# A change to a kernel

A Trainium2 kernel in raw Bass. Each change is traced through the code before it is run; then its result is given, and at the end why.

## The inputs

From the reference program:

~~~python
kernel_name = 'mk_adj_resnorm_d2_adj_r2_a782b7'
_drawn_inputs = setup_inputs
def setup_inputs(seed: int=0):
    np.random.seed(seed)
    _w = jnp.asarray
    def _rec_inputs():
        import jax
        import jax.numpy as jnp
        _gk = jax.random.key(seed)
        x = -0.0002928 + 1 * jax.random.normal(jax.random.fold_in(_gk, 1), (2048, 512), jnp.float32)
        _a = jax.random.bernoulli(jax.random.fold_in(_gk, 2), 0.00390625, (2048, 2048))
        _af = _a.astype(jnp.float32)
        adj = _af
        return (x, adj)
    x, adj = _rec_inputs()
    def _L0_gnn_setup():
        import jax, jax.numpy as jnp
        import numpy as np
        N = 2048
        D_IN = 512
        H = 16
        DH = D_IN // H
        ALPHA = 0.2
        MASK_VAL = -65500.0
        key = jax.random.key(seed)
        ks = jax.random.split(key, 7)
        x = jax.random.normal(ks[0], (N, D_IN), dtype=jnp.float32)
        adj = jax.random.randint(ks[1], (N, N), 0, 2).astype(jnp.float32)
        s = 1.0 / np.sqrt(D_IN)
        W_seq = jax.random.normal(ks[2], (D_IN, D_IN), dtype=jnp.float32) * s
        a1 = jax.random.normal(ks[3], (DH,), dtype=jnp.float32) / np.sqrt(DH)
        a2 = jax.random.normal(ks[4], (DH,), dtype=jnp.float32) / np.sqrt(DH)
        W_out = jax.random.normal(ks[5], (D_IN, D_IN), dtype=jnp.float32) * s
        b_out = jax.random.normal(ks[6], (D_IN,), dtype=jnp.float32) * 0.01
        return {'x': x, 'adj': adj, 'W_seq': W_seq, 'a1': a1, 'a2': a2, 'W_out': W_out, 'b_out': b_out}
    _L0_gnn_all = _L0_gnn_setup()
    _L0_gnn_in = {k: v for k, v in _L0_gnn_all.items() if k in ('W_seq', 'a1', 'a2', 'W_out', 'b_out')}
    del _L0_gnn_all
    def _L1_gnn_setup():
        import jax, jax.numpy as jnp
        import numpy as np
        N = 4096
        D = 512
        def adjacent_mat(adj):
            adj = adj + jnp.eye(adj.shape[0], dtype=adj.dtype)
            deg = jnp.sum(adj, axis=1)
            dinv = jnp.where(deg > 0, deg ** (-0.5), 0.0).astype(adj.dtype)
            return dinv[:, None] * adj * dinv[None, :]
        key = jax.random.key(seed)
        k1, k2 = jax.random.split(key)
        x = jax.random.normal(k1, (N, D), dtype=jnp.float32)
        Coefficient2 = 1e-08 * jnp.ones((N, N), dtype=jnp.float32)
        A = jax.random.uniform(k2, (N, N), dtype=jnp.float32)
        return {'x': x, 'Coefficient2': Coefficient2, 'A': A}
    _L1_gnn_all = _L1_gnn_setup()
    _L1_gnn_in = {k: v for k, v in _L1_gnn_all.items() if k in ()}
    del _L1_gnn_all
    return {'x': x, 'adj': adj, 'L0_gnn_W_seq': _L0_gnn_in['W_seq'], 'L0_gnn_a1': _L0_gnn_in['a1'], 'L0_gnn_a2': _L0_gnn_in['a2'], 'L0_gnn_W_out': _L0_gnn_in['W_out'], 'L0_gnn_b_out': _L0_gnn_in['b_out']}
def setup_inputs(seed=0):
    import zlib
    import numpy as np
    out = dict(_drawn_inputs(seed))
    spreads = {}
    factors = {}
    for name, (base, spread) in spreads.items():
        noise = np.random.default_rng([zlib.crc32(name.encode()), seed]).standard_normal(out[name].shape)
        drawn = base * np.exp(spread * noise) if base else spread * noise
        out[name] = jnp.asarray(drawn.astype(out[name].dtype))
    for name, factor in factors.items():
        out[name] = (out[name] * factor).astype(out[name].dtype)
    return out
~~~

## The kernel

This version passes the check below. Parts that the changes do not touch are left out, as marked.

~~~python
import concourse.bass as bass
from concourse import mybir
from contextlib import ExitStack
N, D, H = 2048, 512, 16
P = 128
NB = N // P
KB = D // P
DH = D // H
C = DH + 1
CH = 512
IPB = 2
NG = NB // IPB
VC = 2 * C
# ... lines 14 to 22 stand in the diff
ALPHA = 0.2
fp32 = mybir.dt.float32
fp16 = mybir.dt.float16
fp8 = mybir.dt.float8e4
u8 = mybir.dt.uint8
i8 = mybir.dt.int8
u32 = mybir.dt.uint32
ALU = mybir.AluOpType
# ... lines 31 to 46 stand in the diff
            return ctx.enter_context(nc.sbuf_tensor(name, shape, dt))
# ... lines 48 to 53 stand in the diff
        seq = sb("seq", [P, NB, H, C], fp32)
        rows = sb("rows", [P, 2, N], fp32)
        vals = sb("vals", [P, 2, NB, 3 * VC], fp16)
        R = sb("R", [P, NB, 2, C], fp32)
        Nm = sb("Nm", [P, NB, C], fp32)
        Wt = sb("Wt", [P, NB, C], fp32)
        bias = sb("bias", [P, D], fp32)
        up = sb("up", [P, NB, H], fp32)
        bcol = sb("bcol", [P, NB, H], fp32)
        negb = sb("negb", [P, NB, H], fp32)
        vv = sb("vv", [P, 2, NB, H], fp32)
        ident = sb("ident", [P, P], fp32)
# ... lines 66 to 70 left out
        cfac = sb("cfac", [P, 3], fp32)
        bmax = sb("bmax", [P, H], fp32)
        bmaxp = sb("bmaxp", [P, H], fp32)
        rsum = sb("rsum", [P, NB], fp32)
        empty = sb("empty", [P, NB], fp32)
# ... lines 76 to 78 left out
        dinv = sb("dinv", [P, NB], fp32)
        stats = sb("stats", [P, 2, 6], fp32)
# ... lines 81 to 95 stand in the diff
        r16 = big[:, 32 * K:64 * K].bitcast(fp16).rearrange("p (b s n) -> p b s n", b=NB, s=2)
        WO = big[:, 32 * K:40 * K].bitcast(fp32).rearrange("p (k n) -> p k n", k=KB)
        rf = rows[:, :, :].rearrange("p s n -> p (s n)")
        t1 = rf[:, 0:2048].rearrange("p (s n) -> p s n", s=4)
        t2 = rf[:, 2048:3072].rearrange("p (s n) -> p s n", s=2)
        t3 = rf[:, 3072:4096].rearrange("p (s n) -> p s n", s=2)
        vf = vals[:, :, :, :].rearrange("p s b c -> p (s b c)")[:, 0:6 * K].bitcast(fp32)
        hT = vf[:, 0:1024].rearrange("p (s k n) -> p s k n", s=2, k=KB)
        xres = vf[:, 1024:2048].rearrange("p (s n) -> p s n", s=2)
        o_sb = vf[:, 2048:3072].rearrange("p (s n) -> p s n", s=2)
        hid = seq[:, :, :, :].rearrange("p b h c -> p b (h c)")[:, :, 0:D]
        x1 = hid
        s_steps, s_rest = s_schedule()
        pb = [ctx.enter_context(nc.psum_tensor(f"pb{k}", [P, CH], fp32)) for k in range(8)]
# ... lines 110 to 123 stand in the diff
        ab_ok = sem("ab_ok")
        g_ok = sem("g_ok")
        g_done = sem("g_done")
        emp = sem("emp")
        adjm_ok = sem("adjm_ok")
        adj_turned = sem("adj_turned")
        adjT_act = sem("adjT_act")
        adjT_dve = sem("adjT_dve")
        s_turned = sem("s_turned")
        s_ok = sem("s_ok")
        arow_mm = sem("arow_mm")
        arow_ok = sem("arow_ok")
        arow_out = sem("arow_out")
        prep = sem("prep")
        bmax_p = sem("bmax_p")
        bmax_ok = sem("bmax_ok")
        e_in = sem("e_in")
        e_ok = sem("e_ok")
        scal_ok = sem("scal_ok")
        rows_in = [sem(f"rows_in{k}") for k in range(2)]
# ... lines 144 to 146 left out
        built = sem("built")
        vals_ok = sem("vals_ok")
        group_done = sem("group_done")
        low_ok = sem("low_ok")
        banks_free = sem("banks_free")
        r_free = sem("r_free")
# ... lines 153 to 156 left out
        h_turned = sem("h_turned")
        hT_ok = sem("hT_ok")
# ... lines 159 to 166 stand in the diff
        mv_ok = sem("mv_ok")
        var_ok = sem("var_ok")
# ... lines 169 to 178 left out
        out_done = [sem(f"out_done{k}") for k in range(2)]
        block = ctx.enter_context(nc.Block())
# ... lines 181 to 207 stand in the diff
                    sp.wait_ge(masked, hp * (2 * NB) + NB * (k + 1))
                    sp.dma_start(rows[:, k, :], a_dram[bass.ds(h + 2, 1), :].broadcast_to((P, N)))\
                      .then_inc(rows_in[k], 16)
            sp.wait_ge(group_done, NG * H)
            sp.dma_start(WO, w_out.rearrange("(k p) n -> p k n", p=P)).then_inc(wo_in, 16)
# ... lines 213 to 219 stand in the diff
                sp.dma_start(out_v[b], o_sb[:, b % 2, :]).then_inc(out_done[b % 2], 16)
            for k in range(2):
                sp.wait_ge(out_done[k], 16 * NB // 2)
        @block.gpsimd
        def _(pool):
            pool.memset(ident[:, :], 0.0).then_inc(consts, 1)
            pool.memset(cneg1[:, :], -1.0).then_inc(consts, 1)
            for k, value in enumerate((1.0, LOW, -1.0)):
                pool.memset(cfac[:, k:k + 1], value).then_inc(consts, 1)
            pool.memset(chalf[:, :], -0.5).then_inc(consts, 1)
# ... lines 230 to 341 stand in the diff
            act.activation(up[:, :, :], Wt[:, :, 0:H], ACT.Exp, scale=ALPHA - 1.0).then_inc(e_ok, 1)
            def compare(slot, t, h):
                act.activation(masks[:, slot, t, :].bitcast(i8), rows[:, 1 - slot, :], ACT.Sign,
                               bias=negb[:, t, bass.ds(h, 1)], scale=-1.0).then_inc(act_masked, 1)
            def lows(n, g):
                act.wait_ge(group_done, n + (NG + 1))
                act.wait_ge(banks_free, n + 7)
# ... lines 349 to 358 stand in the diff
                if not last:
                    act.wait_ge(rows_in[(k + 1) % 2], next_rows)
                    act.wait_ge(group_done, n + NG)
                for t in range(NACT):
                    if not last:
                        compare(k, t, h + 1)
# ... lines 365 to 369 left out
            head(H - 2, NG * (H - 2), 0, 16 * (H // 2), False)
            head(H - 1, NG * (H - 1), 1, 0, True)
            def turn(b):
                act.wait_ge(h_turned, b + 1)
                if b >= 2:
                    act.wait_ge(o_mm, b - 1)
# ... lines 376 to 383 stand in the diff
            act.wait_ge(fin, 3 * H)
            turn(0)
# ... lines 386 to 392 left out
            def lowsum(n):
# ... lines 394 to 396 left out
                act.activation(t2[:, n % 2, :], pb[2 * (n % 4) + 1][:, :], ACT.Copy, scale=1.0 / LOW)\
# ... lines 398 to 400 left out
                lowpart(NB + b, r16[:, b, 1, :])
            for b in range(NB):
# ... lines 403 to 428 stand in the diff
                                pb[5][:, :].rearrange("p (j n) -> p j n", j=4),
                                saturate=False).then_inc(adjT_dve, 1)
            def s_out(n, r, c, bank):
                dve.wait_ge(s_turned, n + 1)
# ... lines 433 to 482 stand in the diff
            dve.sem_inc(banks_free, 8)
            def own_compare(slot, t, h):
                dve.tensor_scalar(masks[:, slot, t, :], rows[:, 1 - slot, :], negb[:, t, bass.ds(h, 1)],
                                  ONE8, ALU.is_gt, ALU.mult).then_inc(dve_cmp, 1)
            def cut(slot, t):
# ... lines 488 to 498 left out
            def take(n, g, head_no):
                if g == 0:
                    dve.wait_ge(r_free, head_no)
# ... lines 502 to 510 left out
            def head(h, hn, n, k, next_rows, acts, cmps, last):
                if not last:
                    dve.wait_ge(rows_in[(k + 1) % 2], next_rows)
                    dve.wait_ge(group_done, n + NG)
# ... lines 515 to 519 left out
            with dve.Fori(0, H // 2 - 1) as hp:
                head(hp * 2, hp * 2 + 1, hp * (2 * NG), 0, hp * 16 + 16,
                     hp * (2 * NACT) + NACT0, hp * (2 * NDVE) + NDVE0, False)
                head(hp * 2 + 1, hp * 2 + 2, hp * (2 * NG) + NG, 1, hp * 16 + 32,
                     hp * (2 * NACT) + (NACT0 + NACT), hp * (2 * NDVE) + (NDVE0 + NDVE), False)
            head(H - 2, H - 1, NG * (H - 2), 0, 16 * (H // 2), NACT0 + NACT * (H - 2),
                 NDVE0 + NDVE * (H - 2), False)
            head(H - 1, H, NG * (H - 1), 1, 0, 0, 0, True)
# ... lines 528 to 537 stand in the diff
                dve.wait_ge(st_ok, n + 1)
                if n >= 4:
# ... lines 540 to 551 stand in the diff
                dve.tensor_scalar(dst, src, scal, None, ALU.mult).then_inc(hi_ok, 1)
                dve.wait_ge(hi_ok, n + 1)
                if n >= 2:
                    dve.wait_ge(part_ok, n - 1)
                dve.scalar_tensor_tensor(t3[:, n % 2, :], src, scal, dst, ALU.mult, ALU.subtract)\
                   .then_inc(lo32_ok, 1)
            def norm(b):
                dve.wait_ge(rstd_ok, b + 1)
                dve.tensor_scalar(x1[:, b, :], t1[:, b % 4, :], mv[:, b % 4, 0:1], rstd[:, b % 4:b % 4 + 1],
                                  ALU.subtract, ALU.mult).then_inc(x1_ok, 1)
# ... lines 562 to 565 left out
            dve.wait_ge(prep, 4)
# ... lines 567 to 581 left out
            def scale_out(b):
# ... lines 583 to 586 left out
                dve.tensor_scalar(o_sb[:, b % 2, :], t1[:, n % 4, :], mv[:, n % 4, 0:1],
                                  rstd[:, n % 4:n % 4 + 1], ALU.subtract, ALU.mult).then_inc(o_ok, 1)
            for b in range(NB):
                total(NB + b)
                t = t1[:, (NB + b) % 4, :]
                dve.scalar_tensor_tensor(t, t, full[:, b:b + 1], x1[:, b, :], ALU.mult, ALU.add).then_inc(p2_y, 1)
# ... lines 593 to 596 left out
            scale_out(NB - 1)
        @block.tensor
# ... lines 599 to 633 stand in the diff
            def turn_s(n, r, c, bank, ring):
                if n >= ring:
                    pe.wait_ge(s_ok, n - ring + 1)
                for j in range(4):
                    last = pe.matmul(bank[:, j * P:(j + 1) * P],
# ... lines 639 to 690 stand in the diff
                slot = 1 - k
                pe.wait_ge(vals_ok, hn)
                pe.wait_ge(masked, tiles)
                for g in range(NG):
                    pe.wait_ge(banks_free, n + (g + 1))
                    gate(pb[g], k)
                    for i in range(IPB):
                        ib = IPB * g + i
                        o = pb[g][:, i * GC:(i + 1) * GC]
                        for jb in range(NB):
                            pe.matmul(o, masks[:, slot, jb, ib * P:(ib + 1) * P].bitcast(fp8),
                                      vals[:, k, jb, 0:GC], start=(jb == 0), stop=False)
                        for jb in range(NB):
# ... lines 704 to 710 stand in the diff
            pe.wait_ge(wo_in, 16)
            pe.wait_ge(fin, 3 * H)
            def turn_h(b):
                if b >= 2:
                    pe.wait_ge(hT_ok, b - 1)
                for k in range(KB):
                    last = pe.transpose(pb[b % 2][:, k * P:(k + 1) * P], hid[:, b, k * P:(k + 1) * P], ident[:, :])
                last.then_inc(h_turned, 1)
            turn_h(0)
            for b in range(NB):
# ... lines 721 to 723 left out
                if b >= 2:
                    pe.wait_ge(t_ok, b - 1)
                for k in range(KB):
                    last = pe.matmul(pb[2 + b % 2][:, :], hT[:, b % 2, k, :], WO[:, k, :],
                                     start=(k == 0), stop=(k == KB - 1))
                last.then_inc(o_mm, 1)
            def product(n, left, right, ready):
                b = n % NB
                for s in range(2):
                    for jb in range(NB):
                        if n % NB == 0 and s == 0:
                            pe.wait_ge(part_ok, ready + jb + 1)
                        last = pe.matmul(pb[2 * (n % 4) + s][:, :], left[:, jb, b * P:(b + 1) * P].bitcast(fp8),
                                         right[:, jb, s, :], start=(jb == 0), stop=(jb == NB - 1))
                last.then_inc(p2_mm, 1)
            pe.wait_ge(t_ok, NB)
# ... lines 740 to 747 left out
def kernel(**inputs):
# ... lines 749 to 753 left out
    arrays, args = {}, []
    for name in _INS:
        a = _np.ascontiguousarray(inputs[name])
# ... lines 757 to 762 stand in the diff
~~~

## The check

Each version is built for the chip and then run in the instruction-level simulator with its race detector on. The run must end, and the outputs must be finite and agree with the reference within bounds. A version can fail by a data race, a semaphore race, a deadlock, NaN or inf, wrong values, a read of memory that it has not written, or a refusal by the build. The simulator fills memory that was never written with NaN and refuses most reads of bytes that still belong to an earlier tile. The race detector takes semaphore waits and drains, with what follows from them, as order. Queue order serves between TensorE's matmuls and transposes, except in the row-tile case below; on another engine it does not order a compute instruction's write after an earlier compute instruction's read, whatever the distance. It also counts as data races, when nothing orders them, two engines on one PSUM bank and 32-partition quadrant, reads included; two matmuls from different row tiles of one tiling mode into one bank and quadrant; and two Pool instructions in which different Q7 cores both read or both write the same 16 partitions, the cores being counted from each operand's start partition. A wait on an engine's compute instruction covers its earlier compute instructions. Most reads of SBUF or PSUM bytes last written under another tensor's name are refused, padding included.

## Change 1, to the kernel above

~~~diff
--- before.py
+++ after.py
@@ -14,9 +14,8 @@
 GC = 2 * VC
 NACT = 9
 NDVE = NB - NACT
-NACT0 = 12
+NACT0 = 9
 NDVE0 = NB - NACT0
-SPS = 5
 LOW = 2.0 ** 11
 VSCALE = 64.0
 EPS = 1e-5
@@ -31,16 +30,21 @@
 ACT = mybir.ActivationFunctionType
 AX = mybir.AxisListType
 ONE8 = 56.0
+SPS = 6
+Q = 4
+FIRST = 2
+TURNS = [[]] * FIRST + [[0, 1], [2], [3, 4], [5], [6, 7], [8], [9, 10], [11], [12, 13], [14], [15]]
+TURNED = list(TURNS)
+TURNS += [[]] * (NB - len(TURNS))
 def s_schedule():
-    waiting, steps = [], []
+    waiting, steps, have = [], [], 0
     for b in range(NB):
-        waiting += [(r, c) for r in range(b) for c in range(NB // 4)
-                    if max(r, 4 * c + 3) == b - 1]
-        steps.append(waiting[:SPS])
-        waiting = waiting[SPS:]
-    waiting += [(r, c) for r in range(NB) for c in range(NB // 4) if max(r, 4 * c + 3) == NB - 1]
+        new = have + (len(TURNS[b - 1]) if b else 0)
+        waiting += [(r, c) for r in range(new) for c in range(NB // 4) if have <= max(r, 4 * c + 3) < new]
+        steps.append(([w for w in waiting[:SPS]], new))
+        waiting, have = waiting[SPS:], new
     return steps, waiting
-def build(nc, x, adj, w_seq, a1, a2, w_out, b_out, out):
+def build(nc, x, x_turned, adj, w_seq, a1, a2, w_out, b_out, out):
     ctx = ExitStack()
     with ctx:
         def sb(name, shape, dt):
@@ -48,6 +52,7 @@
         def sem(name):
             return ctx.enter_context(nc.semaphore(name))
         K = 1024
+        NST = 3
         adjT = sb("adjT", [P, NB, N], u8)
         S8 = sb("S8", [P, NB, N], u8)
         big = sb("big", [P, 64 * K], u8)
@@ -81,15 +86,14 @@
         mv = sb("mv", [P, 4, 2], fp32)
         rstd = sb("rstd", [P, 4], fp32)
         G8 = big[:, 0:32 * K].rearrange("p (b n) -> p b n", b=NB)
-        stage = big[:, 32 * K:48 * K].bitcast(fp32).rearrange("p (s n) -> p s n", s=2)
-        adjm = big[:, 48 * K:52 * K].rearrange("p (s n) -> p s n", s=2)
-        xs = big[:, 52 * K:56 * K].bitcast(fp32).rearrange("p (s n) -> p s n", s=2)
-        xT = big[:, 56 * K:62 * K].bitcast(fp32).rearrange("p (s k n) -> p s k n", s=3, k=KB)
-        wab = big[:, 62 * K:62 * K + 512].bitcast(fp32).rearrange("p (k n) -> p k n", k=KB)
-        a12 = big[:, 63 * K:63 * K + 256].bitcast(fp32).rearrange("p (s n) -> p s n", s=2)
+        stage = big[:, 32 * K:56 * K].bitcast(fp32).rearrange("p (s n) -> p s n", s=NST)
+        adjm = big[:, 56 * K:60 * K].rearrange("p (s n) -> p s n", s=2)
+        wab = big[:, 60 * K:60 * K + 512].bitcast(fp32).rearrange("p (k n) -> p k n", k=KB)
+        a12 = big[:, 61 * K:61 * K + 256].bitcast(fp32).rearrange("p (s n) -> p s n", s=2)
+        xT = seq[:, :, :, :].rearrange("p b h c -> p b (h c)")[:, :, 0:D].rearrange("p b (k i) -> p b k i", k=KB)
         W = vals[:, :, :, :].rearrange("p s b c -> p (s b c)")[:, 0:4 * K].bitcast(fp32)\
             .rearrange("p (k n) -> p k n", k=KB)
-        wtmp = rows[:, 0, :].rearrange("p (k n) -> p k n", k=KB)
+        wtmp = rows[:, :, :].rearrange("p s (k n) -> p s k n", k=KB)
         arow = rows[0:H, 1, :]
         masks = big[:, :].rearrange("p (s b n) -> p s b n", s=2, b=NB)
         z16 = big[:, 0:32 * K].bitcast(fp16).rearrange("p (b s n) -> p b s n", b=NB, s=2)
@@ -110,14 +114,13 @@
         a_dram = nc.dram_tensor("a_rows", (H, N), fp32, kind="Internal").ap()
         w_in = sem("w_in")
         bias_in = sem("bias_in")
-        x_in = [sem(f"x_in{k}") for k in range(2)]
-        adj_in = [sem(f"adj_in{k}") for k in range(2)]
+        x_in = [sem(f"x_in{k}") for k in range(4)]
+        adj_in = [sem(f"adj_in{k}") for k in range(NST)]
         consts = sem("consts")
         ones_in = sem("ones_in")
         wmul = sem("wmul")
+        wmul1 = sem("wmul1")
         wab_ok = sem("wab_ok")
-        x_turned = sem("x_turned")
-        xT_ok = sem("xT_ok")
         seq_mm = sem("seq_mm")
         seq_ok = sem("seq_ok")
         ab_mm = sem("ab_mm")
@@ -159,8 +162,8 @@
         o_mm = sem("o_mm")
         xres_in = [sem(f"xres_in{k}") for k in range(2)]
         t_ok = sem("t_ok")
-        m_ok = sem("m_ok")
         ex_ok = sem("ex_ok")
+        less1 = sem("less1")
         elu_ok = sem("elu_ok")
         res_ok = sem("res_ok")
         st_ok = sem("st_ok")
@@ -181,27 +184,31 @@
         adj_v = adj.rearrange("(b p) n -> b p n", p=P)
         x_v = x.rearrange("(b p) n -> b p n", p=P)
         out_v = out.rearrange("(b p) n -> b p n", p=P)
+        def times_a(engine, s, done):
+            engine.tensor_tensor(wtmp[:, s, :, :].rearrange("p k (h d) -> p (k h) d", d=DH),
+                                 W.rearrange("p k (h d) -> p (k h) d", d=DH),
+                                 a12[:, s, :].unsqueeze(1).broadcast_to((P, KB * H, DH)),
+                                 ALU.mult).then_inc(done, 1)
         @block.sync
         def _(sp):
-            sp.dma_start(xs[:, 0, :], x_v[0]).then_inc(x_in[0], 16)
             sp.dma_start(W, w_seq.rearrange("(k p) n -> p k n", p=P)).then_inc(w_in, 16)
             sp.dma_start(a12[:, 0, :], a1.rearrange("(o d) -> o d", o=1).broadcast_to((P, DH))).then_inc(w_in, 16)
             sp.dma_start(a12[:, 1, :], a2.rearrange("(o d) -> o d", o=1).broadcast_to((P, DH))).then_inc(w_in, 16)
-            sp.dma_start(xs[:, 1, :], x_v[1]).then_inc(x_in[1], 16)
-            for b in range(NB):
-                if b >= 2:
-                    sp.wait_ge(g_ok, b - 1)
-                    sp.wait_ge(adjm_ok, b - 1)
-                sp.dma_start(stage[:, b % 2, :], adj_v[b]).then_inc(adj_in[b % 2], 16)
-                if b + 2 < NB:
-                    sp.wait_ge(x_turned, b + 1)
-                    sp.dma_start(xs[:, b % 2, :], x_v[b + 2]).then_inc(x_in[b % 2], 16)
+            for q in range(4):
+                sp.dma_start(xT[:, 4 * q:4 * q + 4, :, :].rearrange("p b k i -> p b (k i)"),
+                             x_turned[:, 4 * q:4 * q + 4, :]).then_inc(x_in[q], 16)
+            for b in range(NB):
+                if b >= NST:
+                    sp.wait_ge(g_ok, b - NST + 1)
+                    sp.wait_ge(adjm_ok, b - NST + 1)
+                sp.dma_start(stage[:, b % NST, :], adj_v[b]).then_inc(adj_in[b % NST], 16)
+                if b == NST + 1:
+                    sp.wait_ge(arow_ok, 4)
+                    sp.dma_start(a_dram, arow).then_inc(arow_out, 16)
+                    sp.wait_ge(arow_out, 16)
+                    for h in range(2):
+                        sp.dma_start(rows[:, h, :], a_dram[h:h + 1, :].broadcast_to((P, N))).then_inc(rows_in[h], 16)
             sp.dma_start(bias[:, :], b_out.rearrange("(o d) -> o d", o=1).broadcast_to((P, D))).then_inc(bias_in, 16)
-            sp.wait_ge(arow_ok, 4)
-            sp.dma_start(a_dram, arow).then_inc(arow_out, 16)
-            sp.wait_ge(arow_out, 16)
-            for h in range(2):
-                sp.dma_start(rows[:, h, :], a_dram[h:h + 1, :].broadcast_to((P, N))).then_inc(rows_in[h], 16)
             with sp.Fori(0, (H - 2) // 2) as hp:
                 for k in range(2):
                     h = hp * 2 + k
@@ -213,7 +220,7 @@
             sp.wait_ge(group_done, NG * (H + 1))
             for b in range(NB):
                 if b >= 2:
-                    sp.wait_ge(res_ok, b - 1)
+                    sp.wait_ge(elu_ok, b - 1)
                 sp.dma_start(xres[:, b % 2, :], x_v[b]).then_inc(xres_in[b % 2], 16)
             for b in range(NB):
                 sp.wait_ge(o_ok, b + 1)
@@ -230,112 +237,112 @@
             pool.wait_ge(consts, 1)
             pool.affine_select(out=ident[:, :], in_=ident[:, :], compare_op=ALU.not_equal, fill=1.0,
                                base=0, pattern=[[-1, P]], channel_multiplier=1).then_inc(consts, 1)
-            for b in range(NB):
+            pool.wait_ge(w_in, 48)
+            times_a(pool, 0, wmul1)
+            def fill(b):
                 pool.wait_ge(emp, b + 1)
-                pool.wait_ge(adj_in[b % 2], 16 * (b // 2 + 1))
+                pool.wait_ge(adj_in[b % NST], 16 * (b // NST + 1))
                 if b >= 2:
                     pool.wait_ge(adj_turned, 4 * (b - 1))
-                pool.tensor_scalar(adjm[:, b % 2, :], stage[:, b % 2, :], empty[:, b:b + 1], ONE8,
+                pool.tensor_scalar(adjm[:, b % 2, :], stage[:, b % NST, :], empty[:, b:b + 1], ONE8,
                                    ALU.add, ALU.mult).then_inc(adjm_ok, 1)
+            fill(0)
+            fill(1)
             pool.wait_ge(bmax_p, 1)
             pool.partition_all_reduce(bmax[:, :], bmaxp[:, :], P, bass.bass_isa.ReduceOp.max).then_inc(bmax_ok, 1)
-            def factor(k, columns):
-                return cfac[:, k:k + 1].unsqueeze(1).broadcast_to((P, NB, columns))
-            def build(h, before, done):
-                pool.wait_ge(group_done, done)
-                n = before
-                out_slot = vals[:, build.slot, :, :]
+            for b in range(2, NB):
+                fill(b)
+            def factor(k, blocks, columns):
+                return cfac[:, k:k + 1].unsqueeze(1).broadcast_to((P, blocks, columns))
+            def build(h, before, slot, j0, j1, last):
+                n, nb = before, j1 - j0
+                w, dst = Wt[:, j0:j1, :], vals[:, slot, j0:j1, :]
                 for kind in range(2):
                     c0 = 0 if kind == 0 else 2 * VC
                     if kind == 1:
                         pool.wait_ge(built, n)
-                    pool.tensor_tensor(Wt[:, :, :], seq[:, :, bass.ds(h, 1), :],
-                                       vv[:, kind, :, bass.ds(h, 1)].broadcast_to((P, NB, C)),
+                    pool.tensor_tensor(w, seq[:, j0:j1, bass.ds(h, 1), :],
+                                       vv[:, kind, j0:j1, bass.ds(h, 1)].broadcast_to((P, nb, C)),
                                        ALU.mult).then_inc(built, 1)
                     pool.wait_ge(built, n + 1)
-                    pool.tensor_tensor(out_slot[:, :, c0:c0 + C], Wt[:, :, :], factor(0, C),
-                                       ALU.mult).then_inc(built, 1)
+                    pool.tensor_tensor(dst[:, :, c0:c0 + C], w, factor(0, nb, C), ALU.mult).then_inc(built, 1)
                     pool.wait_ge(built, n + 2)
-                    pool.tensor_tensor(Wt[:, :, :], Wt[:, :, :], out_slot[:, :, c0:c0 + C],
-                                       ALU.subtract).then_inc(built, 1)
+                    pool.tensor_tensor(w, w, dst[:, :, c0:c0 + C], ALU.subtract).then_inc(built, 1)
                     pool.wait_ge(built, n + 3)
-                    pool.tensor_tensor(out_slot[:, :, c0 + C:c0 + VC], Wt[:, :, :], factor(1, C),
-                                       ALU.mult).then_inc(built, 1)
+                    pool.tensor_tensor(dst[:, :, c0 + C:c0 + VC], w, factor(1, nb, C), ALU.mult).then_inc(built, 1)
                     n = n + 4
                 pool.wait_ge(built, n)
-                pool.tensor_tensor(out_slot[:, :, VC:2 * VC], out_slot[:, :, 2 * VC:3 * VC], factor(2, VC),
-                                   ALU.mult).then_inc(vals_ok, 1)
-            def finish(h, groups, before):
+                pool.tensor_tensor(dst[:, :, VC:2 * VC], dst[:, :, 2 * VC:3 * VC], factor(2, nb, VC),
+                                   ALU.mult).then_inc(vals_ok if last else built, 1)
+            def finish(h, groups, before, frees):
                 pool.wait_ge(banks_free, groups)
                 pool.tensor_tensor(R[:, :, 1, :], R[:, :, 1, :],
                                    up[:, :, bass.ds(h, 1)].broadcast_to((P, NB, C)), ALU.mult).then_inc(fin, 1)
                 pool.wait_ge(fin, before + 1)
                 pool.tensor_tensor(Nm[:, :, :], R[:, :, 0, :], R[:, :, 1, :], ALU.add).then_inc(r_free, 1)
-                pool.wait_ge(r_free, finish.r)
+                pool.wait_ge(r_free, frees)
                 pool.tensor_tensor(recip[:, :], Nm[:, :, DH], cneg1[:, :], ALU.pow).then_inc(fin, 1)
                 pool.wait_ge(fin, before + 2)
                 pool.tensor_tensor(hid[:, :, bass.ds(h * DH, DH)], Nm[:, :, 0:DH],
                                    recip[:, :].unsqueeze(2).broadcast_to((P, NB, DH)), ALU.mult).then_inc(fin, 1)
             pool.sem_inc(r_free, 1)
-            pool.wait_ge(seq_ok, NB)
-            pool.wait_ge(ones_in, 1)
             pool.wait_ge(scal_ok, 1)
-            pool.wait_ge(consts, 7)
-            build.slot = 0
-            build(0, 0, NG)
+            for q in range(Q):
+                j0, j1 = q * NB // Q, (q + 1) * NB // Q
+                pool.wait_ge(seq_ok, j1)
+                pool.memset(seq[:, j0:j1, :, DH:C], 1.0).then_inc(ones_in, 1)
+                pool.wait_ge(ones_in, q + 1)
+                build(0, 9 * q, 0, j0, j1, q == Q - 1)
+            b0 = 9 * Q - 1
             with pool.Fori(0, H // 2 - 1) as hp:
                 for k in range(2):
-                    build.slot = (k + 1) % 2
                     pool.wait_ge(vals_ok, hp * 2 + (k + 1))
-                    build(hp * 2 + (k + 1), hp * 16 + 8 * (k + 1), hp * (2 * NG) + NG * (k + 1))
-                    finish.r = hp * 2 + (k + 2)
-                    finish(hp * 2 + k, hp * (2 * NG) + (8 + NG * (k + 1)), hp * 6 + 3 * k)
+                    pool.wait_ge(group_done, hp * (2 * NG) + NG * (k + 1))
+                    build(hp * 2 + (k + 1), hp * 16 + (b0 + 8 * k), (k + 1) % 2, 0, NB, True)
+                    finish(hp * 2 + k, hp * (2 * NG) + (8 + NG * (k + 1)), hp * 6 + 3 * k, hp * 2 + (k + 2))
             for h in (H - 2, H - 1):
                 if h == H - 2:
-                    build.slot = 1
                     pool.wait_ge(vals_ok, H - 1)
-                    build(H - 1, 8 * (H - 1), NG * (H - 1))
-                finish.r = h + 2
-                finish(h, 8 + NG * (h + 1), 3 * h)
+                    pool.wait_ge(group_done, NG * (H - 1))
+                    build(H - 1, b0 + 8 * (H - 2), 1, 0, NB, True)
+                finish(h, 8 + NG * (h + 1), 3 * h, h + 2)
             pool.wait_ge(deg_r, 1)
             pool.tensor_tensor(dinv[:, :], deg[:, :], chalf[:, :], ALU.pow).then_inc(deg_ok, 1)
+            def less_one(b):
+                pool.wait_ge(xres_in[b % 2], 16 * (b // 2 + 1))
+                pool.tensor_scalar(xres[:, b % 2, :], xres[:, b % 2, :], -1.0, 1.0, ALU.add, ALU.mult).then_inc(less1, 1)
+            less_one(0)
+            less_one(1)
             for n in range(2 * NB):
                 s = n % 4
+                if 2 <= n + 1 < NB:
+                    less_one(n + 1)
                 pool.wait_ge(mv_ok, n + 1)
                 pool.tensor_scalar(rstd[:, s:s + 1], mv[:, s, 1:2], 1.0, EPS, ALU.mult, ALU.add).then_inc(var_ok, 1)
                 pool.wait_ge(var_ok, n + 1)
                 pool.tensor_tensor(rstd[:, s:s + 1], rstd[:, s:s + 1], chalf[:, 0:1], ALU.pow).then_inc(rstd_ok, 1)
         @block.scalar
         def _(act):
-            def xt_out(b):
-                act.wait_ge(x_turned, b + 1)
-                if b >= 3:
-                    act.wait_ge(ab_mm, b - 2)
-                act.activation(xT[:, b % 3, :, :], pb[0][:, :].rearrange("p (k n) -> p k n", k=KB),
-                               ACT.Copy).then_inc(xT_ok, 1)
+            def halve(b):
+                act.wait_ge(adj_in[b % NST], 16 * (b // NST + 1))
+                act.activation(G8[:, b, :].bitcast(fp8), stage[:, b % NST, :], ACT.Copy, scale=0.5,
+                               accum_out=rsum[:, b:b + 1], saturate=False).then_inc(g_ok, 1)
             def adjt_out(b, c):
                 act.wait_ge(adj_turned, 4 * b + c + 1)
                 act.activation(adjT[:, 4 * c:4 * c + 4, b * P:(b + 1) * P].bitcast(fp8),
-                               pb[4 + c % 2][:, :].rearrange("p (j n) -> p j n", j=4),
+                               pb[2 + c][:, :].rearrange("p (j n) -> p j n", j=4),
                                ACT.Copy, saturate=False).then_inc(adjT_act, 1)
-            xt_out(0)
-            for b in range(NB):
-                if b + 1 < NB:
-                    xt_out(b + 1)
-                act.wait_ge(adj_in[b % 2], 16 * (b // 2 + 1))
-                act.activation(G8[:, b, :].bitcast(fp8), stage[:, b % 2, :], ACT.Copy, scale=0.5,
-                               accum_out=rsum[:, b:b + 1], saturate=False).then_inc(g_ok, 1)
-                if b >= 1:
-                    for c in range(3):
-                        adjt_out(b - 1, c)
+            def seq_out(b):
                 act.wait_ge(seq_mm, b + 1)
-                act.activation(seq[:, b, :, 0:DH], pb[1 + b % 2][:, :].rearrange("p (h d) -> p h d", h=H),
+                act.activation(seq[:, b, :, 0:DH], pb[b % 2][:, :].rearrange("p (h d) -> p h d", h=H),
                                ACT.Copy).then_inc(seq_ok, 1)
             for c in range(4):
                 act.wait_ge(arow_mm, c + 1)
-                act.activation(arow[:, c * CH:(c + 1) * CH], pb[c][0:H, :], ACT.Copy).then_inc(arow_ok, 1)
-            for c in range(3):
-                adjt_out(NB - 1, c)
+                act.activation(arow[:, c * CH:(c + 1) * CH], pb[4 + c][0:H, :], ACT.Copy).then_inc(arow_ok, 1)
+            halve(0)
+            halve(1)
+            for b in range(FIRST):
+                seq_out(b)
             act.wait_ge(e_in, 1)
             act.activation(vv[:, 0, :, :], bcol[:, :, :], ACT.Exp).then_inc(e_ok, 1)
             act.activation(vv[:, 1, :, :], bcol[:, :, :], ACT.Exp, scale=ALPHA).then_inc(e_ok, 1)
@@ -349,10 +356,27 @@
                 act.activation(low[:, g % 2], pb[g][:, 0:IPB * GC].rearrange(
                     "p (i k s c) -> p i k s c", i=IPB, k=2, s=2)[:, :, :, 1, :], ACT.Copy,
                     scale=1.0 / LOW).then_inc(low_ok, 1)
-            act.wait_ge(adjm_ok, NB)
-            act.wait_ge(adj_turned, 4 * NB)
-            act.wait_ge(rows_in[0], 16)
-            for t in range(NACT0):
+            halved, compared = 2, 0
+            for b in range(FIRST, NB):
+                for a in TURNS[b]:
+                    for c in range(3):
+                        adjt_out(a, c)
+                    if halved < NB:
+                        halve(halved)
+                        halved += 1
+                if halved < NB and len(TURNS[b]) < 2 and halved <= TURNS[b + 1][-1]:
+                    halve(halved)
+                    halved += 1
+                seq_out(b)
+                if b >= len(TURNED):
+                    if compared == 0:
+                        act.wait_ge(adjm_ok, NB)
+                        act.wait_ge(adj_turned, 4 * NB)
+                        act.wait_ge(rows_in[0], 16)
+                    for _ in range(3):
+                        compare(1, compared, 0)
+                        compared += 1
+            for t in range(compared, NACT0):
                 compare(1, t, 0)
             act.wait_ge(s_ok, 4 * NB)
             def head(h, n, k, next_rows, last):
@@ -376,8 +400,10 @@
                 act.activation(hT[:, b % 2, :, :], pb[b % 2][:, :].rearrange("p (k n) -> p k n", k=KB),
                                ACT.Copy).then_inc(hT_ok, 1)
             def expo(b):
-                act.wait_ge(m_ok, b + 1)
-                act.activation(t2[:, b % 2, :], t2[:, b % 2, :], ACT.Exp).then_inc(ex_ok, 1)
+                act.wait_ge(t_ok, b + 1)
+                if b >= 2:
+                    act.wait_ge(res_ok, b - 1)
+                act.activation(t2[:, b % 2, :], t1[:, b % 4, :], ACT.Exp).then_inc(ex_ok, 1)
             def lowpart(n, dst):
                 act.wait_ge(lo32_ok, n + 1)
                 act.activation(dst, t3[:, n % 2, :], ACT.Copy, scale=LOW).then_inc(part_ok, 1)
@@ -403,26 +429,42 @@
                 lowsum(NB + b)
         @block.vector
         def _(dve):
-            dve.memset(seq[:, :, :, DH:C], 1.0).then_inc(ones_in, 1)
+            dve.wait_ge(w_in, 48)
+            times_a(dve, 1, wmul)
+            for s, product in ((1, wmul), (0, wmul1)):
+                dve.wait_ge(product, 1)
+                dve.tensor_reduce(wab[:, :, s * H:(s + 1) * H],
+                                  wtmp[:, s, :, :].rearrange("p k (h d) -> p k h d", d=DH),
+                                  axis=AX.X, op=ALU.add).then_inc(wab_ok, 1)
             dve.wait_ge(consts, 7)
             dve.tensor_copy(ident8[:, :], ident[:, :], saturate=False).then_inc(consts, 1)
-            dve.wait_ge(w_in, 48)
-            for s in range(2):
-                if s:
-                    dve.wait_ge(wab_ok, 1)
-                dve.tensor_tensor(wtmp.rearrange("p k (h d) -> p (k h) d", d=DH),
-                                  W.rearrange("p k (h d) -> p (k h) d", d=DH),
-                                  a12[:, s, :].unsqueeze(1).broadcast_to((P, KB * H, DH)),
-                                  ALU.mult).then_inc(wmul, 1)
-                dve.wait_ge(wmul, s + 1)
-                dve.tensor_reduce(wab[:, :, s * H:(s + 1) * H],
-                                  wtmp.rearrange("p k (h d) -> p k h d", d=DH),
-                                  axis=AX.X, op=ALU.add).then_inc(wab_ok, 1)
             dve.wait_ge(consts, 8)
-            def ab_out(b):
-                dve.wait_ge(ab_mm, b + 1)
-                dve.tensor_copy(up[:, b, :], pb[3][:, 0:H]).then_inc(ab_ok, 1)
-                dve.tensor_copy(bcol[:, b, :], pb[3][:, H:2 * H]).then_inc(ab_ok, 1)
+            ab_v = pb[2][:, :].rearrange("p (b s h) -> p b s h", s=2, h=H)
+            dve.wait_ge(ab_mm, 1)
+            dve.tensor_copy(up[:, :, :], ab_v[:, :, 0, :]).then_inc(ab_ok, 1)
+            dve.tensor_copy(bcol[:, :, :], ab_v[:, :, 1, :]).then_inc(ab_ok, 1)
+            dve.wait_ge(ab_ok, 2)
+            dve.tensor_reduce(bmaxp[:, :], bcol[:, :, :].rearrange("p b h -> p h b"), axis=AX.X,
+                              op=ALU.max).then_inc(bmax_p, 1)
+            dve.tensor_scalar(negb[:, :, :], bcol[:, :, :], -1.0, None, ALU.mult).then_inc(prep, 1)
+            def halved(b):
+                dve.wait_ge(g_ok, b + 1)
+                dve.tensor_scalar(empty[:, b:b + 1], rsum[:, b:b + 1], 0.0, None, ALU.is_equal).then_inc(emp, 1)
+                dve.scalar_tensor_tensor(G8[:, b, b * P:(b + 1) * P].bitcast(fp8), ident[:, :], 0.5,
+                                         G8[:, b, b * P:(b + 1) * P].bitcast(fp8),
+                                         ALU.mult, ALU.add, saturate=False).then_inc(g_done, 1)
+            halved(0)
+            halved(1)
+            dve.wait_ge(bmax_ok, 1)
+            bm = bmax[:, :].unsqueeze(1).broadcast_to((P, NB, H))
+            dve.wait_ge(prep, 1)
+            dve.tensor_tensor(bcol[:, :, :], bcol[:, :, :], bm, ALU.subtract).then_inc(prep, 1)
+            dve.tensor_tensor(Wt[:, :, 0:H], up[:, :, :], bm, ALU.add).then_inc(prep, 1)
+            dve.wait_ge(arow_mm, 4)
+            dve.wait_ge(prep, 3)
+            dve.tensor_scalar(Wt[:, :, 0:H], Wt[:, :, 0:H], 0.0, None, ALU.max).then_inc(e_in, 1)
+            dve.wait_ge(e_ok, 3)
+            dve.tensor_scalar(vv[:, :, :, :], vv[:, :, :, :], VSCALE, None, ALU.mult).then_inc(scal_ok, 1)
             def adjt_out(b):
                 dve.wait_ge(adj_turned, 4 * b + 4)
                 dve.tensor_copy(adjT[:, 12:16, b * P:(b + 1) * P].bitcast(fp8),
@@ -433,50 +475,29 @@
                 dve.scalar_tensor_tensor(S8[:, r, c * CH:(c + 1) * CH].bitcast(fp8), bank[:, :], 1.0,
                                          G8[:, r, c * CH:(c + 1) * CH].bitcast(fp8), ALU.mult, ALU.add,
                                          accum_out=degp[:, r, c:c + 1], saturate=False).then_inc(s_ok, 1)
-            n = 0
-            for b in range(NB):
-                dve.wait_ge(g_ok, b + 1)
-                dve.tensor_scalar(empty[:, b:b + 1], rsum[:, b:b + 1], 0.0, None, ALU.is_equal).then_inc(emp, 1)
-                dve.scalar_tensor_tensor(G8[:, b, b * P:(b + 1) * P].bitcast(fp8), ident[:, :], 0.5,
-                                         G8[:, b, b * P:(b + 1) * P].bitcast(fp8),
-                                         ALU.mult, ALU.add, saturate=False).then_inc(g_done, 1)
-                todo = list(s_steps[b])
-                for k in range(4):
-                    if todo:
-                        if n == 0:
-                            dve.wait_ge(g_done, NB // 4)
-                        elif b:
-                            dve.wait_ge(g_done, b)
-                        s_out(n, *todo.pop(0), pb[6 + n % 2])
-                        n += 1
-                if b >= 1:
-                    adjt_out(b - 1)
-                    ab_out(b - 1)
-                for r, c in todo:
-                    s_out(n, r, c, pb[6 + n % 2])
-                    n += 1
-            ab_out(NB - 1)
-            dve.wait_ge(ab_ok, 2 * NB)
-            dve.tensor_reduce(bmaxp[:, :], bcol[:, :, :].rearrange("p b h -> p h b"), axis=AX.X,
-                              op=ALU.max).then_inc(bmax_p, 1)
-            dve.tensor_scalar(negb[:, :, :], bcol[:, :, :], -1.0, None, ALU.mult).then_inc(prep, 1)
+            n, half = 0, 2
+            for b in range(FIRST, NB):
+                todo, have = s_steps[b]
+                todo = list(todo)
+                if todo:
+                    dve.wait_ge(g_done, have)
+                for m in range(max(2, len(TURNS[b]))):
+                    for _ in range(3):
+                        if todo:
+                            s_out(n, *todo.pop(0), pb[6 + n % 2])
+                            n += 1
+                    if m < len(TURNS[b]):
+                        adjt_out(TURNS[b][m])
+                        if half < NB:
+                            halved(half)
+                            half += 1
+                if half < NB and len(TURNS[b]) < 2 and half <= TURNS[b + 1][-1]:
+                    halved(half)
+                    half += 1
             dve.wait_ge(emp, NB)
             dve.tensor_scalar(full[:, :], empty[:, :], -1.0, 1.0, ALU.mult, ALU.add).then_inc(prep, 1)
-            adjt_out(NB - 1)
-            dve.wait_ge(bmax_ok, 1)
-            bm = bmax[:, :].unsqueeze(1).broadcast_to((P, NB, H))
-            dve.wait_ge(prep, 2)
-            dve.tensor_tensor(bcol[:, :, :], bcol[:, :, :], bm, ALU.subtract).then_inc(prep, 1)
-            dve.tensor_tensor(Wt[:, :, 0:H], up[:, :, :], bm, ALU.add).then_inc(prep, 1)
-            dve.wait_ge(arow_mm, 4)
-            dve.wait_ge(prep, 4)
-            dve.tensor_scalar(Wt[:, :, 0:H], Wt[:, :, 0:H], 0.0, None, ALU.max).then_inc(e_in, 1)
-            dve.wait_ge(g_done, NB)
-            for m, (r, c) in enumerate(s_rest):
-                if m == 4:
-                    dve.wait_ge(e_ok, 3)
-                    dve.tensor_scalar(vv[:, :, :, :], vv[:, :, :, :], VSCALE, None, ALU.mult).then_inc(scal_ok, 1)
-                s_out(n, r, c, pb[4 + n % 4])
+            for r, c in s_rest:
+                s_out(n, r, c, pb[6 + n % 2])
                 n += 1
             dve.wait_ge(s_ok, 4 * NB)
             dve.tensor_reduce(deg[:, :], degp[:, :, :], axis=AX.X, op=ALU.add).then_inc(deg_r, 1)
@@ -528,10 +549,6 @@
             def lin(b):
                 dve.wait_ge(o_mm, b + 1)
                 dve.tensor_tensor(t1[:, b % 4, :], pb[2 + b % 2][:, :], bias[:, :], ALU.add).then_inc(t_ok, 1)
-                dve.wait_ge(t_ok, b + 1)
-                if b >= 2:
-                    dve.wait_ge(elu_ok, b - 1)
-                dve.tensor_scalar(t2[:, b % 2, :], t1[:, b % 4, :], 0.0, None, ALU.min).then_inc(m_ok, 1)
             def stat(n, src):
                 dve.wait_ge(mv_ok, n)
                 dve.bn_stats(stats[:, n % 2, :], src).then_inc(st_ok, 1)
@@ -540,12 +557,12 @@
                     dve.wait_ge(rstd_ok, n - 3)
                 dve.bn_aggr(mv[:, n % 4, :], stats[:, n % 2, :]).then_inc(mv_ok, 1)
             def elu(b):
-                t = t1[:, b % 4, :]
+                t, e = t1[:, b % 4, :], t2[:, b % 2, :]
                 dve.wait_ge(ex_ok, b + 1)
-                dve.scalar_tensor_tensor(t, t, 0.0, t2[:, b % 2, :], ALU.max, ALU.add).then_inc(elu_ok, 1)
+                dve.wait_ge(less1, b + 1)
+                dve.scalar_tensor_tensor(e, e, 1.0, xres[:, b % 2, :], ALU.min, ALU.add).then_inc(elu_ok, 1)
                 dve.wait_ge(elu_ok, b + 1)
-                dve.wait_ge(xres_in[b % 2], 16 * (b // 2 + 1))
-                dve.scalar_tensor_tensor(t, t, -1.0, xres[:, b % 2, :], ALU.add, ALU.add).then_inc(res_ok, 1)
+                dve.scalar_tensor_tensor(t, t, 0.0, e, ALU.max, ALU.add).then_inc(res_ok, 1)
                 dve.wait_ge(res_ok, b + 1)
                 stat(b, t)
             def parts(n, src, scal, dst):
@@ -599,35 +616,25 @@
         def _(pe):
             i8m = ident8[:, :]
             pe.sem_inc(group_done, NG)
-            pe.wait_ge(consts, 8)
-            def turn_x(b):
-                pe.wait_ge(x_in[b % 2], 16 * (b // 2 + 1))
-                if b >= 1:
-                    pe.wait_ge(xT_ok, b)
-                for k in range(KB):
-                    last = pe.transpose(pb[0][:, k * P:(k + 1) * P], xs[:, b % 2, k * P:(k + 1) * P], ident[:, :])
-                last.then_inc(x_turned, 1)
-            def ab(b):
-                if b == 0:
-                    pe.wait_ge(wab_ok, 2)
-                if b >= 1:
-                    pe.wait_ge(ab_ok, 2 * b)
-                for k in range(KB):
-                    last = pe.matmul(pb[3][:, 0:2 * H], xT[:, b % 3, k, :],
-                                     wab[:, k, :], start=(k == 0), stop=(k == KB - 1))
-                last.then_inc(ab_mm, 1)
+            def project(b, k):
+                if k == 0 and b % 4 == 0:
+                    pe.wait_ge(x_in[b // 4], 16)
+                if k == 0 and b >= 2:
+                    pe.wait_ge(seq_ok, b - 1)
+                last = pe.matmul(pb[b % 2][:, :], xT[:, b, k, :], W[:, k, :], start=(k == 0), stop=(k == KB - 1))
+                if k == KB - 1:
+                    last.then_inc(seq_mm, 1)
             def turn_adj(b, c):
                 if c == 0:
                     pe.wait_ge(adjm_ok, b + 1)
-                if c >= 2:
-                    pe.wait_ge(adjT_act, 3 * b + c - 1)
-                elif b >= 1 and c == 0:
-                    pe.wait_ge(adjT_act, 3 * b)
-                elif b >= 1:
-                    pe.wait_ge(adjT_dve, b)
+                if b >= 1:
+                    if c < 3:
+                        pe.wait_ge(adjT_act, 3 * (b - 1) + c + 1)
+                    else:
+                        pe.wait_ge(adjT_dve, b)
                 for j in range(4):
                     jb = 4 * c + j
-                    last = pe.matmul(pb[4 + c % 2][:, j * P:(j + 1) * P],
+                    last = pe.matmul(pb[2 + c][:, j * P:(j + 1) * P],
                                      adjm[:, b % 2, jb * P:(jb + 1) * P].bitcast(fp8), i8m,
                                      start=(j == 0), stop=(j == 3), skip_group_check=True)
                 last.then_inc(adj_turned, 1)
@@ -639,52 +646,48 @@
                                      G8[:, 4 * c + j, r * P:(r + 1) * P].bitcast(fp8), i8m,
                                      start=(j == 0), stop=(j == 3), skip_group_check=True)
                 last.then_inc(s_turned, 1)
-            turn_x(0)
+            pe.wait_ge(w_in, 48)
+            for b in range(FIRST):
+                for k in range(KB):
+                    project(b, k)
+            pe.wait_ge(wab_ok, 2)
+            for b in range(NB):
+                if b % 4 == 0:
+                    pe.wait_ge(x_in[b // 4], 16)
+                for k in range(KB):
+                    last = pe.matmul(pb[2][:, b * 2 * H:(b + 1) * 2 * H], xT[:, b, k, :], wab[:, k, :],
+                                     start=(k == 0), stop=(k == KB - 1))
+            last.then_inc(ab_mm, 1)
+            pe.wait_ge(ab_ok, 2)
+            pe.wait_ge(consts, 8)
+            for c in range(4):
+                for j in range(4):
+                    last = pe.matmul(pb[4 + c][0:H, j * P:(j + 1) * P], up[:, 4 * c + j, :], ident[:, :],
+                                     start=(j == 0), stop=(j == 3), skip_group_check=True)
+                last.then_inc(arow_mm, 1)
             n = 0
-            for b in range(NB):
-                if b + 1 < NB:
-                    turn_x(b + 1)
-                pe.wait_ge(xT_ok, b + 1)
-                if b == 0:
-                    pe.wait_ge(w_in, 48)
-                if b >= 2:
-                    pe.wait_ge(seq_ok, b - 1)
-                todo = list(s_steps[b])
+            for b in range(FIRST, NB):
+                todo, have = s_steps[b]
+                todo = list(todo)
                 if todo:
-                    pe.wait_ge(g_done, b)
+                    pe.wait_ge(g_done, have)
+                if b == FIRST:
+                    pe.wait_ge(arow_ok, 4)
                 for k in range(KB):
-                    last = pe.matmul(pb[1 + b % 2][:, :], xT[:, b % 3, k, :], W[:, k, :],
-                                     start=(k == 0), stop=(k == KB - 1))
-                    if k == KB - 1:
-                        last.then_inc(seq_mm, 1)
-                    if b >= 1:
-                        turn_adj(b - 1, k)
-                    if todo:
+                    project(b, k)
+                    for m in range(len(TURNS[b])):
+                        c = k * len(TURNS[b]) + m
+                        turn_adj(TURNS[b][c // 4], c % 4)
+                    for _ in range((len(todo) + KB - k - 1) // (KB - k)):
                         turn_s(n, *todo.pop(0), pb[6 + n % 2], 2)
                         n += 1
-                if b >= 1:
-                    ab(b - 1)
-                for r, c in todo:
-                    turn_s(n, r, c, pb[6 + n % 2], 2)
-                    n += 1
-            ab(NB - 1)
-            pe.wait_ge(xT_ok, NB)
-            pe.wait_ge(seq_ok, NB)
-            pe.wait_ge(ab_ok, 2 * NB)
-            for c in range(4):
-                for j in range(4):
-                    last = pe.matmul(pb[c][0:H, j * P:(j + 1) * P], up[:, 4 * c + j, :], ident[:, :],
-                                     start=(j == 0), stop=(j == 3), skip_group_check=True)
-                last.then_inc(arow_mm, 1)
-            for c in range(4):
-                turn_adj(NB - 1, c)
             pe.wait_ge(g_done, NB)
+            for r, c in s_rest:
+                turn_s(n, r, c, pb[6 + n % 2], 2)
+                n += 1
             pe.wait_ge(adjT_act, 3 * NB)
             pe.wait_ge(adjT_dve, NB)
-            first = n
-            for r, c in s_rest:
-                turn_s(n, r, c, pb[4 + n % 4], 2 if n - first < 4 else 4)
-                n += 1
+            pe.wait_ge(seq_ok, NB)
             def gate(bank, k):
                 pe.matmul(bank[:, 0:1], vals[:, k, 0, 0:P], vals[:, k, 0, 0:1], start=True, stop=True)
             def head(n, k, hn, tiles):
@@ -704,7 +707,6 @@
                             last = pe.matmul(o[:, VC:GC], adjT[:, jb, ib * P:(ib + 1) * P].bitcast(fp8),
                                              vals[:, k, jb, GC:GC + VC], start=False, stop=(jb == NB - 1))
                     last.then_inc(group_done, 1)
-            pe.wait_ge(arow_ok, 4)
             with pe.Fori(0, H // 2) as hp:
                 head(hp * (2 * NG), 0, hp * 2 + 1, hp * (2 * NB) + NB)
                 head(hp * (2 * NG) + NG, 1, hp * 2 + 2, hp * (2 * NB) + 2 * NB)
@@ -757,6 +759,9 @@
         arrays[f"in_{name}"] = a
         args.append(nc.dram_tensor(f"in_{name}", a.shape, _mybir.dt.from_np(a.dtype), kind="ExternalInput").ap())
     out = nc.dram_tensor("out_0", (N, D), fp32, kind="ExternalOutput").ap()
+    turned = _np.ascontiguousarray(arrays["in_x"].reshape(NB, P, KB, P).transpose(3, 0, 2, 1)).reshape(P, NB, D)
+    arrays["in_x_turned"] = turned
+    args.insert(1, nc.dram_tensor("in_x_turned", turned.shape, fp32, kind="ExternalInput").ap())
     build(nc, *args, out)
     r = _run(nc, [arrays], core_ids=[0])
     return r.results[0]["out_0"]
~~~

### Trace

1. Inventory in diff order.
 - Constants: `NACT0` 12→9; `SPS` 5→6; new `Q`, `FIRST`, `TURNS`, `TURNED`. `s_schedule` now returns `(steps, new)` pairs.
 - `build` gains `x_turned`. `stage` gets three slots. `xs` goes, `xT` becomes a view of `seq`, and `wtmp` becomes both halves of `rows`.
 - Semaphores: four `x_in`, three `adj_in`, new `wmul1` and `less1`; `xT_ok`, `m_ok` and the `x_turned` semaphore go.
 - SP: four x loads; the a_dram round trip moves to b == 4; `xres` is reused on `elu_ok`.
 - Pool: takes one `times_a`, splits `fill`, cuts head 0's `build` into four quarters with the ones memset inside, and adds `less_one`.
 - ACT: `halve`, `seq_out` and head 0 compares are interleaved.
 - DVE: batched `ab`, new `halved` schedule, `elu` rewritten.
 - PE: `project`, one `ab` batch into `pb[2]`, `turn_adj` into `pb[2..5]`, s turns into `pb[6..7]`.
 - Host: `x` is turned into a new input.

2. Space in `big`: `stage` takes 3 × 2048 × 4 B = 24 KiB, at 32K–56K; `adjm` ends at 60K, `wab` at 60.5K, `a12` sits at 61K–61.25K. All fit inside 64K without overlap, and no tensor is added in SBUF.

3. Host layout: `in_x.reshape(NB,P,KB,P).transpose(3,0,2,1)` gives [feature within k, b, k, row]. So `xT[:, b, k, :]` is the stationary operand with the contraction on partitions, matching `W[:, k, :]`. That closes.

4. Does `seq_out(b)` overwrite `xT` before PE has read it? `seq` rows are 16 × 33 = 528 wide and `xT` covers 0:512 of the same row. The readers are `project(b, ·)` and the `ab` batch. `act.wait_ge(seq_mm, b + 1)` covers the first. The `ab` batch precedes the four `arow_mm` increments on PE, and ACT passes `act.wait_ge(arow_mm, c + 1)` up to 4 before any `seq_out`. The ones memset waits for `seq_ok` j1, which implies `seq_mm` j1, so it touches only finished rows. Closed.

5. PSUM banks: `project(b)` for b = 2 uses `pb[0]` after `seq_ok` 1, for b = 15 `pb[1]` after `seq_ok` 14; right. `ab` fills 16 × 32 = 512 columns of `pb[2]`. Each `start` clears bits only after earlier groups have finished, so their data stays, as the Trainium skill's PSUM page states (bits cleared, not data). DVE's two reads precede `ab_ok` 2, which PE waits for. `arow` uses `pb[4..7]`, and `pe.wait_ge(arow_ok, 4)` at b == 2 precedes the turns. `turn_adj(b, c)` for b = 1, c = 2 waits `adjT_act` 3, which is block 0's third copy; c = 3 waits `adjT_dve` 1. Closed.

6. Could the start-up deadlock? SP loads stage 3 after `g_ok` 1 and `adjm_ok` 1, stage 4 after 2 and 2. ACT does `halve(0)`, `halve(1)` after `arow_mm`; DVE does `halved(0)`, `halved(1)` before it waits for `bmax_ok`; Pool fills 0 and 1 before the reduce. At b = 2 ACT halves blocks 2 and 3, at b = 3 block 4, so b = 4 with turns [3, 4] finds its inputs. At b = 12 the turn is [15], halved long before. No cycle appears.

7. `wtmp` and `arow`: the DVE reduces raise `wab_ok` to 2 before PE's `ab`, and `arow` is copied only after `arow_mm`. The broadcast into `rows[:, 0, :]` follows `arow_ok` 4. Ordered.

8. Who else lives in `vals` during the prologue? `W = vals[...][:, 0:4 * K]` is 4096 fp16 elements per partition. Slot 0 of `vals` has 16 × 198 = 3168 elements, so all of slot 0 lies within `W`. The removed Pool line was `pool.wait_ge(seq_ok, NB)`: head 0's build began only when every projection had been copied out, hence when PE had finished with `W`. Now the first quarter has `pool.wait_ge(seq_ok, j1)` with j1 = 4, then `build(0, 0, 0, 0, 4, False)`.

9. What does that quarter write? `dst = vals[:, slot, j0:j1, :]` is elements 0–791, which as fp32 are 0–395 of `W[:, 0, :]`. The first write is `pool.tensor_tensor(dst[:, :, c0:c0 + C], ...)`. Readers of those bytes include `project(b, 0)` for every b up to 15.

10. Does another Pool wait hold the quarter back until b = 15 is projected? Before the quarters Pool runs `fill(b)` to 15. `fill(15)` waits `emp` 16 and `adj_turned` 4 × 14 = 56. Blocks 12 and 13 turn at b = 10, so 56 is reached in PE's trip b = 10. `scal_ok` comes far earlier. Hence Pool may enter quarter 0 while PE still has `project(11)` to `project(15)` ahead.

11. Does PE wait for Pool, or Pool for PE, elsewhere? At b = 12 `turn_adj(15, 0)` waits `adjm_ok` 16, which puts `fill(15)` before that turn, but it orders nothing between Pool's later build and PE's `project(13, 0)`, `(14, 0)`, `(15, 0)`. `project` waits only on `x_in` and `seq_ok`. Inside `build`, Pool waits only on `built`. Quarters 1 and 2 need `seq_ok` 8 and 12, leaving elements 792–2375 of `W` exposed in the same way. Only quarter 3 waits for 16. So the write and the reads are unordered in both directions.

12. Remaining places. Quarter counts: each quarter raises `built` by 9 (the last by 8), so b0 = 35 and head 1 starts at `built` 35; consistent. `elu`: min(exp(t), 1) + (xres − 1) + max(t, 0) equals elu(t) + xres; `less_one` waits for `xres_in`, and `elu` waits for `less1`. `expo` writes `t2[b % 2]` after `res_ok` b − 1, the last read of that slot. These close.

13. Weighing: one fault stands. Pool overwrites `W` under head 0's values while PE's projections of later blocks may still read it, with no semaphore between them on any schedule. The forecast is a data race on the `vals`/`W` bytes; spoiled projections would follow as wrong values, but the race is met first.

Verdict before the run: it fails with a data race (chance of passing: 4 in 100).

### Result

The version failed with a data race.

~~~text
RaceCondition: Single-core race (core 0)
WRITE(vals) without proper synchronization with prior op READ(vals) which is PE instruction #461, but this WRITE is only synchronized with PE instructions through #460.
Prior Instruction I-3358 :  PE Matmult wait:S[seq_ok]>=10 out=[dt.float32@pb1_set:[[512, 128], [1, 512]]] in=[dt.float32@vals_set:[[3168, 128], [1, 512]], dt.float32@seq_set+5808:[[8448, 128], [1, 128]]] start_tensor_calc=True stop_tensor_calc=False tile_size=(128, 128) tile_position=(0, 0) 
Current Instruction I-290 :  PL TensorTensor wait:S[built]>=1 out=[dt.float16@vals_set:[[6336, 128], [198, 4], [1, 33]]] in=[dt.float32@Wt_set:[[528, 128], [1, 132]], dt.float32@cfac_set:[[3, 128], [0, 4], [0, 33]]] op=AluOpType.mult  update:S[built]++1
~~~

## Trying a fix

Steps 8–11 found it: PL I-290, waiting `built` 1, is quarter 0's first write into `vals`; PE I-3358, waiting `seq_ok` 10, is `project(11, 0)` reading `W`. The first three quarters need bytes outside `W`; at the tail of `vals`, `W` starts inside block 11.

~~~diff
--- before.py
+++ after.py
@@ -92,5 +92,5 @@
         a12 = big[:, 61 * K:61 * K + 256].bitcast(fp32).rearrange("p (s n) -> p s n", s=2)
         xT = seq[:, :, :, :].rearrange("p b h c -> p b (h c)")[:, :, 0:D].rearrange("p b (k i) -> p b k i", k=KB)
-        W = vals[:, :, :, :].rearrange("p s b c -> p (s b c)")[:, 0:4 * K].bitcast(fp32)\
+        W = vals[:, :, :, :].rearrange("p s b c -> p (s b c)")[:, 2240:2240 + 4 * K].bitcast(fp32)\
             .rearrange("p (k n) -> p k n", k=KB)
         wtmp = rows[:, :, :].rearrange("p s (k n) -> p s k n", k=KB)
@@ -289,5 +289,5 @@
             pool.wait_ge(scal_ok, 1)
             for q in range(Q):
-                j0, j1 = q * NB // Q, (q + 1) * NB // Q
+                j0, j1 = ((0, 4), (4, 8), (8, 11), (11, NB))[q]
                 pool.wait_ge(seq_ok, j1)
                 pool.memset(seq[:, j0:j1, :, DH:C], 1.0).then_inc(ones_in, 1)
~~~

`W` now holds elements 2240–6335, ending exactly at the end of `vals`, at a 4-byte boundary. Quarters 0–2 end at element 2177; the last starts at 2178 after `seq_ok` 16, and slot 1 is built after `vals_ok` 1. Counts of `built` stay 35, and no space is added. The risk is a second fault in code that the simulator had not reached, such as the new `elu` path or the left-out lines. Chance of passing: 83 in 100.

The patched version passed the check.

The patched version passed, which bears out the aliasing as the fault and shows no second one in that run; it was not run on a chip. The patch cures the fault: three quarters no longer touch `W`, and the last still waits for all projections. It gives up equal quarters: block 11 moves into the last, now five blocks and built after `seq_ok` 16. The two hunks were not tested apart.

## Why change 1 failed

The check's rule decides it: a write must be ordered after another engine's earlier reads of its bytes, by semaphore waits or drains and what follows from them, and the queues of two engines give no such order.

Before the change, Pool's `pool.wait_ge(seq_ok, NB)` gave that order, because each `seq_ok` follows the `seq_mm` of its projection. Pool's waits for `bmax_p` and `scal_ok` gave it too, because the last `ab` and the `arow` matmuls came after every projection on PE; the change moves them ahead of `project(2, 0)`, so these waits no longer cover the later projections.

A chip is exposed too. The Trainium skill's architecture overview says engines run in parallel and unsynchronized access to one memory is a real hazard; whether bytes spoil depends on timing, and this was not run on a chip.

The trace in hindsight. Steps 8 to 11 decided it, and they hold: `W` over slot 0, the removed `seq_ok` wait, and the last `fill` ordering Pool only as far as PE's trip b = 10. The read in the message is the first that step 10 listed as still ahead. The failing run stopped at this race, so it tested the closures of steps 4 to 7 only in part and did not reach the `elu` of step 12; the patched version ran to the end with those lines in place and met no fault there.

To carry over. When a whole-buffer build is split into parts with smaller waits, or instructions that its waits covered are moved, check whether the lost order also protected another tensor aliased onto the destination, and find the last read of those aliased bytes.
